# A change to a kernel

A Trainium2 kernel in raw Bass. Each change is traced through the code before it is run; then its result is given, and at the end why.

## The inputs

The reference program's inputs, by name, type and shape:

~~~text
x: float32 [4, 1024, 256]
ctx_1024: float32 [4, 64, 256]
L0_attn_W_qkv: float32 [256, 768]
L0_attn_b_qkv: float32 [768]
L0_attn_W_out: float32 [256, 256]
L0_attn_b_out: float32 [256]
L0_xattn_Wq: float32 [256, 256]
L0_xattn_bq: float32 [256]
L0_xattn_Wk: float32 [256, 256]
L0_xattn_bk: float32 [256]
L0_xattn_Wv: float32 [256, 256]
L0_xattn_bv: float32 [256]
L0_xattn_Wo: float32 [256, 256]
L0_xattn_bo: float32 [256]
L0_ffn_W_fc: float32 [1024, 256]
L0_ffn_ln_w: float32 [1024]
L0_ffn_ln_b: float32 [1024]
L0_ffn_W_proj: float32 [256, 1024]
~~~

## The kernel

This version passes the check below. Parts that the changes do not touch are left out, as marked.

~~~python
from contextlib import ExitStack
import concourse.bass as bass
from concourse import mybir
F32 = mybir.dt.float32
BF16 = mybir.dt.bfloat16
F32R = mybir.dt.float32r
ALU = mybir.AluOpType
ACT = mybir.ActivationFunctionType
AX = mybir.AxisListType
P = 128
B, S, E = 4, 1024, 256
H, D = 16, 16
CTX = 64
F = 1024
T = B * S
CH = 512
NCH = T // CH
BLK = CH // P
KT = E // P
HG = 4
NG = H // HG
GROUPS = B * NG
KB = S // P
QC = S // CH
MSLOTS = 66
UNITS = QC * KB
MAXT = UNITS * 4
SLOTS_Q = (0, 0, 1, 1, 0, 2)
SLOTS_K = (0, 1, 0, 1, 2, 0)
STACK = len(SLOTS_Q) * D
ROWS = STACK + 3
GROUP_LOADS = 16 * (2 * len(SLOTS_Q) + 1)
HT = F // P
PAIRS = H // 2
LN_EPS = 1e-5
ABS_EPS = 1e-6
X_T2, X_Q2, X_S, X_PT, X_PV, X_O2, X_OUT, X_T3 = 0, 2, (4, 12), (8, 16), 20, 22, (24, 25), 26
X_TILES = 28
X_BEFORE = [sum(i % 4 == r for i in X_OUT) for r in range(4)]
C_LOADS = 16 * (2 * KT + 7 + 9)
O_WRITES = 16 * (HG + 1)
PREP_STEPS = 2 + 2 * B + 2 + 4 + 2
SQ = QC * CH * H // P
def max_slot(t):
    return t + (t >= 8) + (t >= 40)
M_SLOTS = (41, 8)
def is_score(i):
    return any(s <= i < s + BLK for s in X_S)
def frees_before(i):
    return sum(1 for j in range(i % 4, i, 4) if not is_score(j))
X_USES = [frees_before(X_TILES + (r - X_TILES) % 4) for r in range(4)]
def free_count(c, i):
    return c * X_USES[i % 4] + frees_before(i) + X_BEFORE[i % 4]
def done_count(c, i):
    missing = sum(j <= i for j in X_OUT) if isinstance(c, int) and c == NCH - 1 else 0
    return X_TILES * c + i + 1 + len(X_OUT) - missing
def x1_count(c, k):
    r = X_OUT[k] % 4
    return c * X_USES[r] + X_BEFORE[r]
def build(nc, x, ctxT, wqkv, bqk, bv, wout, bout, wqT, bq2, wkT, bk2, wvT, bv2, woT, bo2,
          wfcT, lnw, lnb, wpT, ident_in, head_mask_in, half_mask_in, out):
    qk_scratch = nc.dram_tensor("qk_scratch", (3, 2 * E, T), BF16, kind="Internal").ap()
    v_scratch = nc.dram_tensor("v_scratch", (B, NG, P, KB, P), F32, kind="Internal").ap()
    m_scratch = nc.dram_tensor("m_scratch", (2 * GROUPS, 3, HG, CH), BF16, kind="Internal").ap()
    o_scratch = nc.dram_tensor("o_scratch", (NCH, E, CH), F32, kind="Internal").ap()
    s_scratch = nc.dram_tensor("s_scratch", (B, H, QC, CH), F32, kind="Internal").ap()
    r_scratch = nc.dram_tensor("r_scratch", (B, H, QC, CH), F32, kind="Internal").ap()
# ... lines 68 to 70 left out
    with ctx:
        def sb(name, shape, dt=F32, where=ctx):
            return where.enter_context(nc.sbuf_tensor(name, shape, dt))
        def sem(name):
            return ctx.enter_context(nc.semaphore(name))
        ps = ctx.enter_context(nc.psum_tensor("ps", [P, 8, 512], F32))
        ident = sb("ident", [P, P])
        ident_b = sb("ident_b", [P, P], BF16)
        head_mask = sb("head_mask", [P, 8])
# ... lines 80 to 88 left out
        b_o2 = sb("b_o2", [P, E])
        ln_w = sb("ln_w", [P, HT])
        ln_b = sb("ln_b", [P, HT])
        w_out = sb("w_out", [P, KT, E])
        w_q2 = sb("w_q2", [P, KT, E])
        w_o2 = sb("w_o2", [P, KT, E])
        t_fc = sb("t_fc", [P, KT, F])
        t_p = sb("t_p", [P, HT, E])
        b_f = sb("b_f", [P, E])
        s_c = sb("s_c", [P, B, SQ])
# ... lines 99 to 109 left out
        w_fc = sb("w_fc", [P, KT, F], F32, ab)
        w_p = sb("w_p", [P, HT, E], F32, ab)
        w_qkv = sb("w_qkv", [P, KT, 3 * E], F32, ab)
        w_k2 = sb("w_k2", [P, KT, E], F32, ab)
# ... lines 114 to 141 left out
        x1_b = sb("x1_b", [P, BLK, E])
        x2 = sb("x2", [P, BLK, E])
        x2_f = sb("x2_f", [P, 2, BLK, E])
        xn_1 = sb("xn_1", [P, BLK, E])
        xn_2 = sb("xn_2", [P, BLK, E])
        xn2T = sb("xn2T", [P, KT, CH])
        xn3T = sb("xn3T", [P, 2, KT, CH])
        q2T = sb("q2T", [P, KT, CH])
        kcur = sb("kcur", [P, KT * 8 * CTX])
        vcur = sb("vcur", [P, PAIRS, 2 * D])
        nmx = sb("nmx", [P, 2, 8])
        pe_ = sb("pe_", [P, BLK, CH])
        pT = sb("pT", [P, 2, 4, CH])
        psum = sb("psum", [P, 2, 8])
        rsum = sb("rsum", [P, 2, 8])
        o2T = sb("o2T", [P, KT, CH])
        gl = sb("gl", [P, 2, F])
        fstats = sb("fstats", [P, 2, 2, 6])
        fmv = sb("fmv", [P, 2, 2])
        fveps = sb("fveps", [P, 2])
        frstd = sb("frstd", [P, 2])
        xhat = sb("xhat", [P, BLK, F])
        fT = sb("fT", [P, 2, 2, CH])
        xo = sb("xo", [P, BLK, E])
        a_weights = sem("a_weights")
        c_weights = sem("c_weights")
        const_set = sem("const_set")
        ident_b_set = sem("ident_b_set")
        ones_set = sem("ones_set")
        abs_summed = sem("abs_summed")
        x_loaded = sem("x_loaded")
        stats_done = sem("stats_done")
        mv_ready = sem("mv_ready")
        veps_done = sem("veps_done")
        rstd_ready = sem("rstd_ready")
        xn_ready = sem("xn_ready")
        tr_done = sem("tr_done")
        xT_copied = sem("xT_copied")
        v_mm_done = sem("v_mm_done")
        v_copied = sem("v_copied")
# ... lines 182 to 226 left out
        frstd_ready = sem("frstd_ready")
        xhat_done = sem("xhat_done")
        hT_done = sem("hT_done")
        xh_high = sem("xh_high")
        fh_ready = sem("fh_ready")
        ft_ready = sem("ft_ready")
        acc_done = sem("acc_done")
        out_added = sem("out_added")
        out_written = sem("out_written")
        block = ctx.enter_context(nc.Block())
        @block.sync
        def _(sp):
            for n, (t, d) in enumerate(((ident, ident_in), (w_qkv, wqkv.rearrange("(k p) n -> p k n", p=P)),
                                        (b_qk, bqk), (b_v, bv.partition_broadcast(P)))):
                sp.dma_start(t[:], d).then_inc(a_weights, 16)
# ... lines 242 to 252 left out
            def load_group(b, g):
                for slots, base, dst in ((SLOTS_Q, 0, Qs[g]), (SLOTS_K, E, Ks[g])):
                    for i, part in enumerate(slots):
                        rows = qk_scratch[part, base + g * HG * D:base + (g + 1) * HG * D, bass.ts(b, S)]
                        sp.dma_start(dst[i * D:(i + 1) * D, :, :],
                                     rows.rearrange("(j d) t -> d j t", d=D)).then_inc(group_loaded[g], 16)
                sp.dma_start(Vs[g][:], v_scratch[b, g]).then_inc(group_loaded[g], 16)
# ... lines 260 to 270 left out
            def m_rows(f, g, qc):
                sp.wait_ge(m_copied, f + 1)
                sp.dma_start(m_scratch[f].rearrange("s j (k q) -> (s j k) q", q=P), mt[:]).then_inc(m_written, 16)
                sp.wait_ge(m_written, 16 * (f + 1))
                sp.dma_start(Qs[g][STACK:ROWS, :, qc * CH:(qc + 1) * CH], m_scratch[f]).then_inc(m_loaded, 16)
            def sums(scratch, b):
                return scratch[b].rearrange("h c (s q) -> (h c s) q", q=SQ)
            def r_write(b):
                sp.dma_start(sums(r_scratch, b), s_c[:, b, :]).then_inc(r_written, 16)
            def o_write(G, b, g, qc):
                sp.wait_ge(o_copied, 2 * G + qc + 1)
                for j in range(HG):
                    rows = slice((g * HG + j) * D, (g * HG + j + 1) * D)
                    sp.dma_start(o_scratch[b * QC + qc, rows, :], ot[32 * j:32 * j + D, :]).then_inc(o_written, 16)
                sp.dma_start(s_scratch[b, g * HG:(g + 1) * HG, qc, :], ot[D:P:2 * D, :]).then_inc(o_written, 16)
            m_rows(0, 0, 0)
            def phase_b(b, last):
                for g in range(NG):
                    G = b * NG + g
# ... lines 290 to 305 left out
            def load_o(b, qc):
                sp.dma_start(on_raw[:], o_scratch[b * QC + qc].rearrange("(k p) t -> p k t", p=P)).then_inc(on_loaded, 16)
                for k in range(KT):
                    sp.dma_start(r_raw[:, k, :], r_scratch[b, k * 8:(k + 1) * 8, qc, None, :].broadcast_to([8, D, CH])
                                 ).then_inc(on_loaded, 16)
            def load_xc(c):
                sp.dma_start(x_in[:], x_v[c]).then_inc(xc_loaded, 16)
# ... lines 313 to 321 left out
            def write_out(c):
                sp.wait_ge(out_added, 2 * c + 2)
                sp.dma_start(out_v[c], xo[:]).then_inc(out_written, 16)
            def phase_c(c, b, qc, first=False, last=False):
                if not last:
                    sp.wait_ge(o_normed, c + 1)
                    load_o(b, qc)
                    sp.wait_ge(xb_ready, c + 1)
                    load_xc(c + 1)
                if not first:
                    write_out(c - 2)
# ... lines 333 to 346 left out
        def _(pool):
# ... lines 348 to 353 left out
            def make_rstd(n, par=0):
                pool.wait_ge(mv_ready, n + 1)
                pool.tensor_tensor(veps[:, par], mv[:, par, :, 1], eps[:], ALU.add).then_inc(veps_done, 1)
                pool.wait_ge(veps_done, n + 1)
                pool.tensor_tensor(rstd[:, par], veps[:, par], mhalf[:], ALU.pow).then_inc(rstd_ready, 1)
            def part3(c, m):
                pool.wait_ge(part2_done, 4 * c + m + 1)
                pool.tensor_tensor(parts[:, m, 2, :], rest[:, m % 2, :], parts[:, m, 1, :],
                                   ALU.subtract).then_inc(parts_ready, 1)
# ... lines 363 to 384 left out
            def f_rstd(c, blk):
                n = BLK * c + blk
                s = blk % 2
                pool.wait_ge(fmv_ready, n + 1)
                pool.tensor_tensor(fveps[:, s:s + 1], fmv[:, s, 1:2], eps[:, 0:1], ALU.add).then_inc(fveps_done, 1)
                pool.wait_ge(fveps_done, n + 1)
                pool.tensor_tensor(frstd[:, s:s + 1], fveps[:, s:s + 1], mhalf[:, 0:1], ALU.pow).then_inc(frstd_ready, 1)
            def x_plus_b(c):
                pool.wait_ge(xc_loaded, 16 * (c + 1))
                pool.tensor_tensor(x_b[:], x_in[:], b_out[:, None, :].broadcast_to([P, BLK, E]),
                                   ALU.add).then_inc(xb_ready, 1)
            def normalise(c):
                pool.wait_ge(on_loaded, 16 * (1 + KT) * (c + 1))
                pool.tensor_tensor(onT[:], on_raw[:], r_raw[:], ALU.mult).then_inc(o_normed, 1)
            def probabilities(c, m, blk):
                n = 8 * c + 4 * m + blk
                pool.wait_ge(rsum_done, n + 1)
                p = pe_[:, blk, :].rearrange("p (h t) -> p h t", h=8)
                pool.tensor_tensor(p, p, rsum[:, blk % 2, :, None].broadcast_to([P, 8, CTX]), ALU.mult).then_inc(p_ready, 1)
            def x1_plus_b(c):
                for k in range(2):
                    pool.wait_ge(x_free[X_OUT[k] % 4], x1_count(c, k))
                pool.tensor_tensor(x1_b[:], x1[:], b_o2[:, None, :].broadcast_to([P, BLK, E]),
                                   ALU.add).then_inc(x1b_ready, 1)
            def x2_plus_b(c, c_min):
                if c_min >= 2:
                    pool.wait_ge(out_added, 2 * (c - 1))
                for i in (X_O2, X_O2 + 1):
                    pool.wait_ge(x_free[i % 4], free_count(c, i) + 1)
                pool.tensor_tensor(x2_f[:, c_min % 2], x2[:], b_f[:, None, :].broadcast_to([P, BLK, E]),
                                   ALU.add).then_inc(x2_kept, 1)
            pool.wait_ge(c_weights, C_LOADS)
            pool.wait_ge(prep_done, PREP_STEPS)
            normalise(0)
            x_plus_b(0)
            make_rstd(NCH)
            def phase_c(c, c_min=2, last=False):
                def ffn(blk):
                    if c_min >= 1:
                        f_rstd(c - 1, blk)
                x1_plus_b(c)
                if not last:
                    x_plus_b(c + 1)
                    normalise(c + 1)
                for m in range(KT):
                    for blk in range(BLK):
                        probabilities(c, m, blk)
                ffn(0)
                ffn(1)
                make_rstd(NCH + 2 * c + 1, 1)
                ffn(2)
                ffn(3)
                if not last:
                    make_rstd(NCH + 2 * c + 2)
                x2_plus_b(c, c_min)
            phase_c(0, 0)
            phase_c(1, 1)
            with pool.Fori(1, B - 1) as b:
                phase_c(2 * b, 2)
                phase_c(2 * b + 1, 3)
            phase_c(NCH - 2, 2)
            phase_c(NCH - 1, 3, last=True)
            for blk in range(BLK):
                f_rstd(NCH - 1, blk)
        @block.scalar
        def _(act):
            for h in range(2):
                for k in range(KT):
# ... lines 453 to 460 left out
            act.wait_ge(a_weights, 16 * 4)
            act.activation(ident_b[:], ident[:], ACT.Copy).then_inc(ident_b_set, 1)
            def xT_copy(c, par):
                for k in range(KT):
                    act.wait_ge(tr_done, 2 * c + k + 1)
                    act.activation(xnT_a[:, par, k, :], ps[:, k, :], ACT.Copy).then_inc(xT_copied, 1)
            def part1(c, m):
                act.wait_ge(qk_mm_done, 4 * c + m + 1)
                if m == 0:
                    act.wait_ge(parts_written, 16 * 4 * c)
                act.activation(parts[:, m, 0, :], ps[:, 4 + m, :], ACT.Identity,
                               bias=b_qk[:, m:m + 1]).then_inc(part1_done, 1)
            def part2(c, m):
                act.wait_ge(rest_done, 4 * c + m + 1)
                act.activation(parts[:, m, 1, :], rest[:, m % 2, :], ACT.Copy).then_inc(part2_done, 1)
# ... lines 476 to 499 left out
            def m_copy(f, qc):
                act.wait_ge(m_transposed, f + 1)
                act.wait_ge(m_written, 16 * f)
                act.activation(mt[:], ps[:, 5 + M_SLOTS[qc] % 3, :].bitcast(BF16)[0:48, 0:P], ACT.Copy).then_inc(m_copied, 1)
            def exps(U, par):
                for h in range(2):
                    act.wait_ge(st_done, 2 * U + h + 1)
                    act.activation(prob[:, par, h].rearrange("p a q -> p (a q)"),
                                   ps[:, 2 * h:2 * h + 2, :].rearrange("p a q -> p (a q)"),
                                   ACT.Exp).then_inc(exp_done, 1)
# ... lines 510 to 512 left out
            def phase_b(b, last):
                for g in range(NG):
                    G = b * NG + g
                    end = last and g == NG - 1
                    for s in range(UNITS):
                        U = G * UNITS + s
# ... lines 519 to 522 left out
                        if not (end and s == UNITS - 1):
                            act.wait_ge(pv_done, U)
                            exps(U + 1, (s + 1) % 2)
                        if s % KB == KB - 1:
                            qc = s // KB
                            act.wait_ge(pv_done, U + 1)
                            act.wait_ge(o_written, O_WRITES * (2 * G + qc))
                            act.activation(ot[:], ps[:, 4, :], ACT.Copy).then_inc(o_copied, 1)
            phase_b(0, False)
            with act.Fori(1, B - 1) as b:
                phase_b(b, False)
            phase_b(B - 1, True)
            def x_ready(c, i):
                act.wait_ge(x_done, done_count(c, i))
            def x_copy(c, i, dst, done=None):
                x_ready(c, i)
                act.activation(dst, ps[:, i % 4, :], ACT.Copy).then_inc(done or x_free[i % 4], 1)
            def gelu(c, blk):
                act.wait_ge(fc_done, BLK * c + blk + 1)
                act.wait_ge(xhat_done, BLK * c + max(blk - 1, 0))
                r = 4 + 2 * (blk % 2)
                act.activation(gl[:, blk % 2, :], ps[:, r:r + 2, :].rearrange("p a q -> p (a q)"),
                               ACT.Gelu).then_inc(gelu_done, 1)
            def ft_high(c, t):
                act.wait_ge(hT_done, HT * c + t + 1)
                act.activation(fT[:, t % 2, 0, :].bitcast(F32R), ps[:, 4 + t % 2, :], ACT.Identity,
                               scale=ln_w[:, t:t + 1]).then_inc(fh_ready, 1)
            def c_exp(c, m, blk):
                act.wait_ge(nmx_done, 8 * c + 4 * m + blk + 1)
                i = X_S[m] + blk
                for h in range(8):
                    a = act.activation(pe_[:, blk, h * CTX:(h + 1) * CTX], ps[:, i % 4, h * CTX:(h + 1) * CTX], ACT.Exp,
                                       bias=nmx[:, blk % 2, h:h + 1])
                a.then_inc(exp2_done, 1)
            def keys_and_values(b):
                act.activation(kcur[:], kbd[:, b], ACT.Copy).then_inc(kv_copied, 1)
                act.activation(vcur[:], vbd[:, b], ACT.Copy).then_inc(kv_copied, 1)
            def phase_c(c, b, c_min=2, last=False):
                def second(f, *a):
                    if c_min >= 2:
                        f(c - 2, *a)
                def first(f, *a):
                    if c_min >= 1:
                        f(c - 1, *a)
                def pT_copy(m, blk):
                    i = X_PT[m] + blk
                    x_ready(c, i)
                    act.activation(pT[:, m, :, blk * P:(blk + 1) * P],
                                   ps[:, i % 4, :].rearrange("p (r q) -> p r q", r=4),
                                   ACT.Copy).then_inc(x_free[i % 4], 1)
                for t in range(3):
                    second(ft_high, t)
                for k in range(KT):
                    x_copy(c, X_T2 + k, xn2T[:, k, :])
                second(ft_high, 3)
                for m in range(KT):
                    x_ready(c, X_Q2 + m)
                    act.activation(q2T[:, m, :], ps[:, (X_Q2 + m) % 4, :], ACT.Identity,
                                   scale=float(D) ** -0.5, bias=b_q2[:, m:m + 1]).then_inc(x_free[(X_Q2 + m) % 4], 1)
                c_exp(c, 0, 0)
                second(ft_high, 4)
                c_exp(c, 0, 1)
                second(ft_high, 5)
                c_exp(c, 0, 2)
                pT_copy(0, 0)
                c_exp(c, 0, 3)
                pT_copy(0, 1)
                second(ft_high, 6)
                pT_copy(0, 2)
                pT_copy(0, 3)
                c_exp(c, 1, 0)
                c_exp(c, 1, 1)
                second(ft_high, 7)
                c_exp(c, 1, 2)
                c_exp(c, 1, 3)
                pT_copy(1, 0)
                pT_copy(1, 1)
                first(gelu, 0)
                first(gelu, 1)
                pT_copy(1, 2)
                pT_copy(1, 3)
                for k in range(KT):
                    x_copy(c, X_PV + k, o2T[:, k, :])
                first(gelu, 2)
                if not last:
                    keys_and_values(b)
                first(gelu, 3)
                for k in range(KT):
                    x_copy(c, X_T3 + k, xn3T[:, 0, k, :].bitcast(F32R), xh_high)
            act.wait_ge(prep_done, PREP_STEPS)
            keys_and_values(0)
            phase_c(0, 0, 0)
            phase_c(1, 1, 1)
            with act.Fori(1, B - 1) as b:
                phase_c(2 * b, b)
                phase_c(2 * b + 1, b + 1)
            phase_c(NCH - 2, B - 1)
            phase_c(NCH - 1, None, last=True)
            for t in range(HT):
                ft_high(NCH - 2, t)
            for blk in range(BLK):
                gelu(NCH - 1, blk)
            for t in range(HT):
                ft_high(NCH - 1, t)
        @block.vector
        def _(dve):
            dve.memset(vx[:, :, :, D:32], float(E) ** 0.5).then_inc(ones_set, 1)
            def ln_stats(n, src, par=0):
                for blk in range(BLK):
                    i = dve.bn_stats(stats[:, par, blk, :], src[:, blk, :])
                i.then_inc(stats_done, 1)
                dve.wait_ge(stats_done, n + 1)
                dve.tensor_copy(touch[:], stats[:, par, 0, 0:1])
                for blk in range(BLK):
                    i = dve.bn_aggr(mv[:, par, blk, :], stats[:, par, blk, :])
                i.then_inc(mv_ready, 1)
            def ln_apply(n, src, dst, par=0):
                dve.wait_ge(rstd_ready, n + 1)
                for blk in range(BLK):
                    i = dve.tensor_scalar(dst[:, blk, :], src[:, blk, :], mv[:, par, blk, 0:1], rstd[:, par, blk:blk + 1],
                                          ALU.subtract, ALU.mult)
                i.then_inc(xn_ready, 1)
            def a_stats(c):
                dve.wait_ge(x_loaded, 16 * (c + 1))
                ln_stats(c, xa)
            def a_apply(c):
                dve.wait_ge(tr_done, 2 * c)
                ln_apply(c, xa, xn_a)
            def v_copy(c):
                dve.wait_ge(v_written, 16 * NG * c)
                for i in range(2):
                    dve.wait_ge(v_mm_done, 2 * c + i + 1)
                    dve.tensor_tensor(vx[:, 2 * i:2 * i + 2, :, 0:D],
                                      ps[:, 2 + i, :].rearrange("p (b h d) -> p b h d", b=2, h=H),
                                      b_v[:].rearrange("p (b h d) -> p b h d", b=1, h=H).broadcast_to([P, 2, H, D]),
                                      ALU.add).then_inc(v_copied, 1)
            def rest1(c, m):
                dve.wait_ge(parts_ready, 4 * c + max(m - 1, 0))
                dve.wait_ge(part1_done, 4 * c + m + 1)
                dve.scalar_tensor_tensor(out=rest[:, m % 2, :], in0=ps[:, 4 + m, :], scalar=b_qk[:, m:m + 1],
                                         in1=parts[:, m, 0, :], op0=ALU.add, op1=ALU.subtract).then_inc(rest_done, 1)
            def phase_a(c, last):
                if not last:
                    a_stats(c + 1)
                v_copy(c)
                if not last:
                    a_apply(c + 1)
                for m in range(4):
                    rest1(c, m)
# ... lines 672 to 679 left out
            def reduce_tile(G, t):
                dve.wait_ge(max_mm_done, MAXT * G + t + 1)
                qc, i = divmod(t, MAXT // 2)
                dve.tensor_reduce(maxes[:, qc, i // 2, i % 2:i % 2 + 1], ps[:, 5 + max_slot(t) % 3, :], AX.X,
                                  ALU.max).then_inc(max_reduced, 1)
# ... lines 685 to 702 left out
            def max_pass(G, splits=True):
                for t in range(MAXT):
                    reduce_tile(G, t)
                    if t % (MAXT // 2) < 5:
                        if t >= MAXT // 2:
                            split_max(2 * G, 0, t - MAXT // 2)
                        elif splits:
                            split_max(2 * G - 1, 1, t)
            max_pass(0, False)
            def phase_b(b, last):
                for g in range(NG - 1 if last else NG):
                    max_pass(b * NG + g + 1)
# ... lines 715 to 720 left out
            def reciprocals(n, lo, hi):
                dve.wait_ge(s_loaded, 16 * hi)
                dve.reciprocal(s_c[:, lo:hi, :], s_c[:, lo:hi, :]).then_inc(recip_done, 1)
# ... lines 724 to 727 left out
            for m in range(KT):
                src = ps[:, 5, m * B * CTX:(m + 1) * B * CTX].rearrange("p (b t) -> p b t", b=B)
                for h in range(8):
                    i = dve.tensor_scalar(kbd[:, :, (m * 8 + h) * CTX:(m * 8 + h + 1) * CTX], src, b_k2[:, m:m + 1], head_mask[:, h:h + 1],
                                          ALU.add, ALU.mult)
            i.then_inc(prep_done, 1)
# ... lines 734 to 757 left out
            for i, (w, ternary) in enumerate(((w_fc, t_fc), (w_p, t_p))):
# ... lines 759 to 766 left out
                dve.wait_ge(prep_done, n)
            dve.tensor_tensor(vx[:, 0:2].rearrange("p b h d -> p (b h d)").rearrange("p (t c) -> p t c", t=HT),
                              ln_b[:, :, None].broadcast_to([P, HT, P]),
                              ones[:, None, :].broadcast_to([P, HT, P]), ALU.mult).then_inc(prep_done, 1)
            n += 1
            dve.wait_ge(prep_mm, 5)
# ... lines 773 to 775 left out
            def x_ready(c, i):
                dve.wait_ge(x_done, done_count(c, i))
            def add_tile(c, i, dst, src, k):
                x_ready(c, i)
                dve.tensor_tensor(dst[:, 2 * k:2 * k + 2, :], ps[:, i % 4, :].rearrange("p (b e) -> p b e", b=2),
                                  src[:, 2 * k:2 * k + 2, :], ALU.add).then_inc(x_free[i % 4], 1)
            def x_sums(c, m, blk):
                n = 8 * c + 4 * m + blk
                dve.wait_ge(exp2_done, n + 1)
                dve.tensor_reduce(psum[:, blk % 2, :], pe_[:, blk, :].rearrange("p (h t) -> p h t", h=8), AX.X,
                                  ALU.add).then_inc(psum_done, 1)
            def x_recip(c, m, blk, first):
                n = 8 * c + 4 * m + blk
                if not first or 4 * m + blk >= 2:
                    dve.wait_ge(p_ready, n - 1)
                dve.wait_ge(psum_done, n + 1)
                dve.reciprocal(rsum[:, blk % 2, :], psum[:, blk % 2, :]).then_inc(rsum_done, 1)
            def scores(c, m, blk, first):
# ... lines 794 to 796 left out
                k = blk % 2
                if not first or 4 * m + blk >= 2:
                    dve.wait_ge(exp2_done, 8 * c + 4 * m + blk - 1)
                dve.tensor_reduce(nmx[:, k, :], s, AX.X, ALU.max, negate=True).then_inc(nmx_done, 1)
                if blk:
                    x_sums(c, m, blk - 1)
                    x_recip(c, m, blk - 1, first)
            def f_stats(c, blk):
                n = BLK * c + blk
                k = blk % 2
                dve.wait_ge(gelu_done, n + 1)
                for h in range(2):
                    i = dve.bn_stats(fstats[:, k, h, :], gl[:, k, h * 512:(h + 1) * 512])
                i.then_inc(fstats_done, 1)
                dve.wait_ge(fstats_done, n + 1)
                dve.tensor_copy(touch[:], fstats[:, k, 0, 0:1])
                dve.bn_aggr(fmv[:, k, :], fstats[:, k, :, :]).then_inc(fmv_ready, 1)
            def f_apply(c, blk):
                k = blk % 2
                dve.wait_ge(frstd_ready, BLK * c + blk + 1)
                dve.tensor_scalar(xhat[:, blk, :], gl[:, k, :], fmv[:, k, 0:1], frstd[:, k:k + 1],
                                  ALU.subtract, ALU.mult).then_inc(xhat_done, 1)
            def x1_half(c, k):
                r = X_OUT[k] % 4
                dve.wait_ge(x_done, (k + 1) if isinstance(c, int) and c == 0 else done_count(c - 1, X_OUT[k]))
                dve.tensor_tensor(x1[:, 2 * k:2 * k + 2, :], ps[:, r, :].rearrange("p (b e) -> p b e", b=2),
                                  x_b[:, 2 * k:2 * k + 2, :], ALU.add).then_inc(x_free[r], 1)
            def x1_stats(c):
                for k in range(2):
                    dve.wait_ge(x_free[X_OUT[k] % 4], x1_count(c, k))
                ln_stats(NCH + 2 * c, x1)
            def ft_low(c, t):
                dve.wait_ge(fh_ready, HT * c + t + 1)
                dve.scalar_tensor_tensor(out=fT[:, t % 2, 1, :].bitcast(F32R), in0=ps[:, 4 + t % 2, :],
                                         scalar=ln_w[:, t:t + 1], in1=fT[:, t % 2, 0, :],
                                         op0=ALU.mult, op1=ALU.subtract).then_inc(ft_ready, 1)
            def x3_low(c):
                for k in range(KT):
                    i = X_T3 + k
                    dve.wait_ge(xh_high, KT * c + k + 1)
                    dve.tensor_tensor(xn3T[:, 1, k, :].bitcast(F32R), ps[:, i % 4, :], xn3T[:, 0, k, :],
                                      ALU.subtract).then_inc(x_free[i % 4], 1)
            def f_out(c, par):
                dve.wait_ge(acc_done, c + 1)
                dve.wait_ge(x2_kept, c + 1)
                dve.wait_ge(out_written, 16 * c)
                for i in range(2):
                    dve.tensor_tensor(xo[:, 2 * i:2 * i + 2, :], ps[:, 6 + i, :].rearrange("p (b e) -> p b e", b=2),
                                      x2_f[:, par, 2 * i:2 * i + 2, :], ALU.add).then_inc(out_added, 1)
            dve.wait_ge(xb_ready, 1)
            for k in range(2):
                x1_half(0, k)
            x1_stats(0)
            def phase_c(c, c_min=2, last=False):
                def second(f, *a):
                    if c_min >= 2:
                        f(c - 2, *a)
                def first(f, *a):
                    if c_min >= 1:
                        f(c - 1, *a)
                fresh = c_min == 0
                ln_apply(NCH + 2 * c, x1, xn_1)
                for t in range(2, 4):
                    second(ft_low, t)
                scores(c, 0, 0, fresh)
                scores(c, 0, 1, fresh)
                second(ft_low, 4)
                scores(c, 0, 2, fresh)
                second(ft_low, 5)
                scores(c, 0, 3, fresh)
                if fresh:
                    reciprocals(1, B - 1, B)
                x_sums(c, 0, 3)
                x_recip(c, 0, 3, fresh)
                second(ft_low, 6)
                scores(c, 1, 0, fresh)
                scores(c, 1, 1, fresh)
                second(ft_low, 7)
                scores(c, 1, 2, fresh)
                second(f_out, c_min % 2)
                scores(c, 1, 3, fresh)
                x_sums(c, 1, 3)
                x_recip(c, 1, 3, fresh)
                first(f_stats, 0)
                first(f_apply, 0)
                first(f_stats, 1)
                first(f_apply, 1)
                dve.wait_ge(x1b_ready, c + 1)
                if not fresh:
                    dve.wait_ge(x2_kept, c)
                for k in range(2):
                    add_tile(c, X_O2 + k, x2, x1_b, k)
                for i in (X_O2, X_O2 + 1):
                    dve.wait_ge(x_free[i % 4], free_count(c, i) + 1)
                ln_stats(NCH + 2 * c + 1, x2, 1)
                first(f_stats, 2)
                ln_apply(NCH + 2 * c + 1, x2, xn_2, 1)
                first(f_apply, 2)
                first(f_stats, 3)
                if not last:
                    dve.wait_ge(xb_ready, c + 2)
                    x1_half(c + 1, 0)
                first(f_apply, 3)
                if not last:
                    x1_half(c + 1, 1)
                    x1_stats(c + 1)
                first(ft_low, 0)
                x3_low(c)
                first(ft_low, 1)
            phase_c(0, 0)
            phase_c(1, 1)
            with dve.Fori(1, B - 1) as b:
                phase_c(2 * b, 2)
                phase_c(2 * b + 1, 3)
            phase_c(NCH - 2, 2)
            phase_c(NCH - 1, 3, last=True)
            for t in range(2, HT):
                ft_low(NCH - 2, t)
            f_out(NCH - 2, 0)
            for blk in range(BLK):
                f_stats(NCH - 1, blk)
                f_apply(NCH - 1, blk)
            for t in range(HT):
                ft_low(NCH - 1, t)
            f_out(NCH - 1, 1)
        @block.tensor
        def _(pe):
            def mm(o, lhsT, rhs, k, n, **kw):
                return pe.matmul(o, lhsT, rhs, start=(k == 0), stop=(k == n - 1), **kw)
            def a_transpose(c):
                pe.wait_ge(xn_ready, c + 1)
                pe.wait_ge(xT_copied, 2 * c)
                for k in range(KT):
                    for blk in range(BLK):
                        i = pe.transpose(ps[:, k, blk * P:(blk + 1) * P], xn_a[:, blk, k * P:(k + 1) * P], ident[:])
                    i.then_inc(tr_done, 1)
            def a_v(c, par):
                pe.wait_ge(xT_copied, 2 * c + 2)
                pe.wait_ge(v_copied, 2 * c)
                for blk in range(BLK):
                    for k in range(KT):
                        i = mm(ps[:, 2 + blk // 2, (blk % 2) * E:(blk % 2 + 1) * E],
                               xnT_a[:, par, k, blk * P:(blk + 1) * P], w_qkv[:, k, 2 * E:3 * E], k, KT)
                    if blk % 2:
                        i.then_inc(v_mm_done, 1)
            def a_qk(c, m, par, first):
                if not first:
                    pe.wait_ge(rest_done, 4 * c + m - 3)
                for k in range(KT):
                    i = mm(ps[:, 4 + m, :], w_qkv[:, k, m * P:(m + 1) * P], xnT_a[:, par, k, :], k, KT)
                i.then_inc(qk_mm_done, 1)
            def phase_a(c, par, last=False):
                first = isinstance(c, int) and c == 0
                a_v(c, par)
                a_qk(c, 0, par, first)
                if not last:
                    a_transpose(c + 1)
                for m in range(1, 4):
                    a_qk(c, m, par, first)
# ... lines 956 to 964 left out
            def prepare(n):
                if n == 0:
# ... lines 967 to 969 left out
                    for m in range(KT):
                        for k in range(KT):
                            i = mm(ps[:, 5, m * B * CTX:(m + 1) * B * CTX].rearrange("p (b t) -> p b t", b=B),
                                   w_k2[:, k, m * P:(m + 1) * P], ctx_dup[:, k, :, 0, :], k, KT)
                elif n <= 2:
                    for b in (2 * n - 2, 2 * n - 1):
                        for k in range(KT):
                            i = mm(ps[:, 5 + n, (b % 2) * E:(b % 2 + 1) * E],
                                   ctx_dup[:, k, b, :, :].rearrange("p c t -> p (c t)"), w_v2[:, k, :], k, KT)
                elif n == 4:
                    pe.wait_ge(prep_done, PREP_STEPS - 1)
                    lb = vx[:, 0:2].rearrange("p b h d -> p (b h d)")
                    for t in range(HT):
                        i = mm(ps[:, 6, 0:E], lb[:, t * P:(t + 1) * P], t_p[:, t, :], t, HT)
                else:
                    pe.wait_ge(abs_summed, 2)
# ... lines 986 to 1000 left out
            def max_tile(G, g, t, first=False):
                qc, i = divmod(t, MAXT // 2)
                j, blk, half = i // 8, (i % 8) // 2, i % 2
                q0 = qc * CH + blk * P
                slot_free(G, max_slot(t), first)
                pe.matmul(ps[:, 5 + max_slot(t) % 3, :], Qs[g][0:STACK, j, q0:q0 + P],
                          Ks[g][0:STACK, j, half * 512:(half + 1) * 512], start=True, stop=True).then_inc(max_mm_done, 1)
# ... lines 1008 to 1042 left out
            def phase_b(b, last):
                for g in range(NG):
                    G = b * NG + g
                    end = last and g == NG - 1
                    g1 = (g + 1) % NG
                    for s in range(UNITS):
                        U = G * UNITS + s
# ... lines 1050 to 1080 left out
            def x_bank(c, i):
                before = i - 4
                if is_score(before):
                    m = 0 if before < X_S[1] else 1
                    pe.wait_ge(exp2_done, 8 * c + 4 * m + before - X_S[m] + 1)
                else:
                    pe.wait_ge(x_free[i % 4], free_count(c, i))
                return i % 4
            def pair_of_blocks(r, t, lhs, w):
                for h in range(2):
                    blk = 2 * t + h
                    for k in range(KT):
                        n = mm(ps[:, r, h * E:(h + 1) * E], lhs[:, k, blk * P:(blk + 1) * P], w[:, k, :], k, KT)
                n.then_inc(x_done, 1)
            def transposes(c, i, xn):
                for k in range(KT):
                    r = x_bank(c, i + k)
                    for blk in range(BLK):
                        n = pe.transpose(ps[:, r, blk * P:(blk + 1) * P], xn[:, blk, k * P:(k + 1) * P], ident[:])
                    n.then_inc(x_done, 1)
            def ready(c, i):
                pe.wait_ge(x_free[i % 4], free_count(c, i) + 1)
            def q2(c):
                for k in range(KT):
                    ready(c, X_T2 + k)
                for m in range(KT):
                    r = x_bank(c, X_Q2 + m)
                    for k in range(KT):
                        n = mm(ps[:, r, :], w_q2[:, k, m * P:(m + 1) * P], xn2T[:, k, :], k, KT)
                    n.then_inc(x_done, 1)
            def x_scores(c, m, blocks):
# ... lines 1112 to 1120 left out
                              start=True, stop=True).then_inc(x_done, 1)
            def x_pT(c, m, blocks):
                for blk in blocks:
                    r = x_bank(c, X_PT[m] + blk)
                    pe.wait_ge(p_ready, 8 * c + 4 * m + blk + 1)
                    for pr in range(4):
                        n = pe.transpose(ps[:, r, pr * P:(pr + 1) * P], pe_[:, blk, pr * P:(pr + 1) * P], ident[:])
                    n.then_inc(x_done, 1)
            def x_values(c):
                for m in range(KT):
                    for blk in range(BLK):
                        ready(c, X_PT[m] + blk)
                    r = x_bank(c, X_PV + m)
                    for pr in range(4):
                        n = pe.matmul(ps[32 * pr:32 * pr + 32, r, :], vcur[:, 4 * m + pr, :], pT[:, m, pr, :],
                                      start=True, stop=True)
                    n.then_inc(x_done, 1)
            def fc(c, blk):
                if blk == 0:
                    for i in (X_T3, X_T3 + 1):
                        ready(c, i)
                    pe.wait_ge(ft_ready, HT * c)
                elif blk == 1:
                    pe.wait_ge(out_added, 2 * c)
                else:
                    pe.wait_ge(gelu_done, BLK * c + blk - 1)
                for h in range(2):
                    for n, (part, k) in enumerate((part, k) for part in range(2) for k in range(KT)):
                        i = mm(ps[:, 4 + 2 * (blk % 2) + h, :], xn3T[:, part, k, blk * P:(blk + 1) * P].bitcast(F32R),
                               t_fc[:, k, h * 512:(h + 1) * 512].bitcast(F32R), n, 2 * KT)
                i.then_inc(fc_done, 1)
            def f_tile(c, t):
                if t < HT:
                    if t == 0:
                        pe.wait_ge(xhat_done, BLK * (c + 1))
                    elif t >= 2:
                        pe.wait_ge(ft_ready, HT * c + t - 1)
                    for blk in range(BLK):
                        i = pe.transpose(ps[:, 4 + t % 2, blk * P:(blk + 1) * P], xhat[:, blk, t * P:(t + 1) * P], ident[:])
                    i.then_inc(hT_done, 1)
                if t >= 1:
                    pe.wait_ge(ft_ready, HT * c + t)
                    for blk in range(BLK):
                        for part in range(2):
                            i = pe.matmul(ps[:, 6 + blk // 2, (blk % 2) * E:(blk % 2 + 1) * E],
                                          fT[:, (t - 1) % 2, part, blk * P:(blk + 1) * P].bitcast(F32R),
                                          t_p[:, t - 1, :].bitcast(F32R),
                                          start=(t == 1 and blk % 2 == 0 and part == 0), stop=(t == HT and part == 1),
                                          skip_group_check=True)
                    if t == HT:
                        i.then_inc(acc_done, 1)
            def phase_c(c, c_min=2, last=False):
                def second(f, *a):
                    if c_min >= 2:
                        f(c - 2, *a)
                def first(f, *a):
                    if c_min >= 1:
                        f(c - 1, *a)
                for t in range(3):
                    second(f_tile, t)
                pe.wait_ge(xn_ready, NCH + 2 * c + 1)
                transposes(c, X_T2, xn_1)
                second(f_tile, 3)
                q2(c)
                x_scores(c, 0, (0, 1))
                second(f_tile, 4)
                x_scores(c, 0, (2, 3))
                second(f_tile, 5)
                x_pT(c, 0, (0, 1))
                second(f_tile, 6)
                x_pT(c, 0, (2, 3))
                x_scores(c, 1, (0, 1))
                second(f_tile, 7)
                x_scores(c, 1, (2, 3))
                second(f_tile, 8)
                first(fc, 0)
                x_pT(c, 1, (0, 1))
                first(fc, 1)
                x_pT(c, 1, (2, 3))
                x_values(c)
                first(fc, 2)
                for k in range(KT):
                    ready(c, X_PV + k)
                for t in range(2):
                    pair_of_blocks(x_bank(c, X_O2 + t), t, o2T, w_o2)
                first(fc, 3)
                if not last:
                    pe.wait_ge(o_normed, c + 2)
                    for t in range(2):
                        pair_of_blocks(x_bank(c, X_OUT[t]), t, onT, w_out)
                pe.wait_ge(xn_ready, NCH + 2 * c + 2)
                transposes(c, X_T3, xn_2)
            pe.wait_ge(o_normed, 1)
            for t in range(2):
                pair_of_blocks(X_OUT[t] % 4, t, onT, w_out)
            phase_c(0, 0)
            phase_c(1, 1)
            with pe.Fori(2, NCH - 1) as c:
                phase_c(c)
            phase_c(NCH - 1, last=True)
            for t in range(HT + 1):
                f_tile(NCH - 2, t)
            for blk in range(BLK):
                fc(NCH - 1, blk)
            for t in range(HT + 1):
                f_tile(NCH - 1, t)
def kernel(x, ctx_1024, L0_attn_W_qkv, L0_attn_b_qkv, L0_attn_W_out, L0_attn_b_out,
           L0_xattn_Wq, L0_xattn_bq, L0_xattn_Wk, L0_xattn_bk, L0_xattn_Wv, L0_xattn_bv, L0_xattn_Wo, L0_xattn_bo,
           L0_ffn_W_fc, L0_ffn_ln_w, L0_ffn_ln_b, L0_ffn_W_proj):
    import numpy as np
    import concourse.bacc as bacc
    from concourse.bass_utils import run_bass_kernel_spmd
    def columns(v):
        return np.asarray(v).reshape(-1, P).T
    rows = np.arange(P)[:, None]
    arrays = {
        "x": np.asarray(x).reshape(T, E),
        "ctxT": np.asarray(ctx_1024).reshape(B * CTX, E).T,
        "wqkv": L0_attn_W_qkv, "bqk": columns(np.asarray(L0_attn_b_qkv)[:2 * E]), "bv": np.asarray(L0_attn_b_qkv)[2 * E:],
        "wout": L0_attn_W_out, "bout": L0_attn_b_out,
        "wqT": np.asarray(L0_xattn_Wq).T, "bq2": columns(L0_xattn_bq),
        "wkT": np.asarray(L0_xattn_Wk).T, "bk2": columns(L0_xattn_bk),
        "wvT": np.asarray(L0_xattn_Wv).T, "bv2": L0_xattn_bv,
        "woT": np.asarray(L0_xattn_Wo).T, "bo2": L0_xattn_bo,
        "wfcT": np.asarray(L0_ffn_W_fc).T, "lnw": columns(L0_ffn_ln_w), "lnb": columns(L0_ffn_ln_b),
        "wpT": np.asarray(L0_ffn_W_proj).T,
        "ident": np.eye(P, dtype=np.float32),
        "head_mask": (rows // D == np.arange(8)[None]).astype(np.float32),
        "half_mask": (rows // CTX == np.arange(2)[None]).astype(np.float32),
    }
    arrays = {f"in_{n}": np.ascontiguousarray(a) for n, a in arrays.items()}
    nc = bacc.Bacc("TRN2", target_bir_lowering=False, num_devices=1)
    args = [nc.dram_tensor(n, a.shape, mybir.dt.from_np(a.dtype), kind="ExternalInput").ap() for n, a in arrays.items()]
    out = nc.dram_tensor("out", (T, E), F32, kind="ExternalOutput").ap()
    build(nc, *args, out)
    r = run_bass_kernel_spmd(nc, [arrays], core_ids=[0])
    return r.results[0]["out"].reshape(B, S, E)
~~~

## The check

Each version is built for the chip and then run in the instruction-level simulator with its race detector on. The run must end, and the outputs must be finite and agree with the reference within bounds. A version can fail by a data race, a semaphore race, a deadlock, NaN or inf, wrong values, a read of memory that it has not written, or a refusal by the build. The simulator fills memory that was never written with NaN and refuses most reads of bytes that still belong to an earlier tile.

## Change 1, to the kernel above

~~~diff
--- before.py
+++ after.py
@@ -40,6 +40,7 @@
 C_LOADS = 16 * (2 * KT + 7 + 9)
 O_WRITES = 16 * (HG + 1)
 PREP_STEPS = 2 + 2 * B + 2 + 4 + 2
+TAIL = ((1, 2), (3,), (4, 5), (6, 7))
 SQ = QC * CH * H // P
 def max_slot(t):
     return t + (t >= 8) + (t >= 40)
@@ -161,6 +162,7 @@
         fveps = sb("fveps", [P, 2])
         frstd = sb("frstd", [P, 2])
         xhat = sb("xhat", [P, BLK, F])
+        xhat_last = pT[:].rearrange("p m r q -> p (m r q)").rearrange("p (b f) -> p b f", b=BLK)
         fT = sb("fT", [P, 2, 2, CH])
         xo = sb("xo", [P, BLK, E])
         a_weights = sem("a_weights")
@@ -429,10 +431,9 @@
                 for m in range(KT):
                     for blk in range(BLK):
                         probabilities(c, m, blk)
-                ffn(0)
-                ffn(1)
+                for blk in range(3):
+                    ffn(blk)
                 make_rstd(NCH + 2 * c + 1, 1)
-                ffn(2)
                 ffn(3)
                 if not last:
                     make_rstd(NCH + 2 * c + 2)
@@ -537,10 +538,10 @@
             def x_copy(c, i, dst, done=None):
                 x_ready(c, i)
                 act.activation(dst, ps[:, i % 4, :], ACT.Copy).then_inc(done or x_free[i % 4], 1)
-            def gelu(c, blk):
+            def gelu(c, blk, base=4):
                 act.wait_ge(fc_done, BLK * c + blk + 1)
                 act.wait_ge(xhat_done, BLK * c + max(blk - 1, 0))
-                r = 4 + 2 * (blk % 2)
+                r = base + 2 * (blk % 2)
                 act.activation(gl[:, blk % 2, :], ps[:, r:r + 2, :].rearrange("p a q -> p (a q)"),
                                ACT.Gelu).then_inc(gelu_done, 1)
             def ft_high(c, t):
@@ -570,7 +571,7 @@
                     act.activation(pT[:, m, :, blk * P:(blk + 1) * P],
                                    ps[:, i % 4, :].rearrange("p (r q) -> p r q", r=4),
                                    ACT.Copy).then_inc(x_free[i % 4], 1)
-                for t in range(3):
+                for t in range(1, 3):
                     second(ft_high, t)
                 for k in range(KT):
                     x_copy(c, X_T2 + k, xn2T[:, k, :])
@@ -604,9 +605,10 @@
                 for k in range(KT):
                     x_copy(c, X_PV + k, o2T[:, k, :])
                 first(gelu, 2)
+                first(gelu, 3)
                 if not last:
                     keys_and_values(b)
-                first(gelu, 3)
+                first(ft_high, 0)
                 for k in range(KT):
                     x_copy(c, X_T3 + k, xn3T[:, 0, k, :].bitcast(F32R), xh_high)
             act.wait_ge(prep_done, PREP_STEPS)
@@ -618,10 +620,10 @@
                 phase_c(2 * b + 1, b + 1)
             phase_c(NCH - 2, B - 1)
             phase_c(NCH - 1, None, last=True)
-            for t in range(HT):
-                ft_high(NCH - 2, t)
             for blk in range(BLK):
-                gelu(NCH - 1, blk)
+                for t in TAIL[blk]:
+                    ft_high(NCH - 2, t)
+                gelu(NCH - 1, blk, 0)
             for t in range(HT):
                 ft_high(NCH - 1, t)
         @block.vector
@@ -811,10 +813,10 @@
                 dve.wait_ge(fstats_done, n + 1)
                 dve.tensor_copy(touch[:], fstats[:, k, 0, 0:1])
                 dve.bn_aggr(fmv[:, k, :], fstats[:, k, :, :]).then_inc(fmv_ready, 1)
-            def f_apply(c, blk):
+            def f_apply(c, blk, dst=xhat):
                 k = blk % 2
                 dve.wait_ge(frstd_ready, BLK * c + blk + 1)
-                dve.tensor_scalar(xhat[:, blk, :], gl[:, k, :], fmv[:, k, 0:1], frstd[:, k:k + 1],
+                dve.tensor_scalar(dst[:, blk, :], gl[:, k, :], fmv[:, k, 0:1], frstd[:, k:k + 1],
                                   ALU.subtract, ALU.mult).then_inc(xhat_done, 1)
             def x1_half(c, k):
                 r = X_OUT[k] % 4
@@ -881,6 +883,8 @@
                 first(f_apply, 0)
                 first(f_stats, 1)
                 first(f_apply, 1)
+                first(f_stats, 2)
+                first(f_apply, 2)
                 dve.wait_ge(x1b_ready, c + 1)
                 if not fresh:
                     dve.wait_ge(x2_kept, c)
@@ -889,9 +893,6 @@
                 for i in (X_O2, X_O2 + 1):
                     dve.wait_ge(x_free[i % 4], free_count(c, i) + 1)
                 ln_stats(NCH + 2 * c + 1, x2, 1)
-                first(f_stats, 2)
-                ln_apply(NCH + 2 * c + 1, x2, xn_2, 1)
-                first(f_apply, 2)
                 first(f_stats, 3)
                 if not last:
                     dve.wait_ge(xb_ready, c + 2)
@@ -900,6 +901,7 @@
                 if not last:
                     x1_half(c + 1, 1)
                     x1_stats(c + 1)
+                ln_apply(NCH + 2 * c + 1, x2, xn_2, 1)
                 first(ft_low, 0)
                 x3_low(c)
                 first(ft_low, 1)
@@ -910,12 +912,13 @@
                 phase_c(2 * b + 1, 3)
             phase_c(NCH - 2, 2)
             phase_c(NCH - 1, 3, last=True)
-            for t in range(2, HT):
-                ft_low(NCH - 2, t)
+            for blk in range(BLK):
+                for t in TAIL[blk]:
+                    if t > 1:
+                        ft_low(NCH - 2, t)
+                f_stats(NCH - 1, blk)
+                f_apply(NCH - 1, blk, xhat_last)
             f_out(NCH - 2, 0)
-            for blk in range(BLK):
-                f_stats(NCH - 1, blk)
-                f_apply(NCH - 1, blk)
             for t in range(HT):
                 ft_low(NCH - 1, t)
             f_out(NCH - 1, 1)
@@ -1135,28 +1138,30 @@
                         n = pe.matmul(ps[32 * pr:32 * pr + 32, r, :], vcur[:, 4 * m + pr, :], pT[:, m, pr, :],
                                       start=True, stop=True)
                     n.then_inc(x_done, 1)
-            def fc(c, blk):
+            def fc(c, blk, base=4):
                 if blk == 0:
                     for i in (X_T3, X_T3 + 1):
                         ready(c, i)
-                    pe.wait_ge(ft_ready, HT * c)
+                    if base:
+                        pe.wait_ge(ft_ready, HT * c)
                 elif blk == 1:
-                    pe.wait_ge(out_added, 2 * c)
+                    if base:
+                        pe.wait_ge(out_added, 2 * c)
                 else:
                     pe.wait_ge(gelu_done, BLK * c + blk - 1)
                 for h in range(2):
                     for n, (part, k) in enumerate((part, k) for part in range(2) for k in range(KT)):
-                        i = mm(ps[:, 4 + 2 * (blk % 2) + h, :], xn3T[:, part, k, blk * P:(blk + 1) * P].bitcast(F32R),
+                        i = mm(ps[:, base + 2 * (blk % 2) + h, :], xn3T[:, part, k, blk * P:(blk + 1) * P].bitcast(F32R),
                                t_fc[:, k, h * 512:(h + 1) * 512].bitcast(F32R), n, 2 * KT)
                 i.then_inc(fc_done, 1)
-            def f_tile(c, t):
+            def f_tile(c, t, src=xhat):
                 if t < HT:
                     if t == 0:
                         pe.wait_ge(xhat_done, BLK * (c + 1))
                     elif t >= 2:
                         pe.wait_ge(ft_ready, HT * c + t - 1)
                     for blk in range(BLK):
-                        i = pe.transpose(ps[:, 4 + t % 2, blk * P:(blk + 1) * P], xhat[:, blk, t * P:(t + 1) * P], ident[:])
+                        i = pe.transpose(ps[:, 4 + t % 2, blk * P:(blk + 1) * P], src[:, blk, t * P:(t + 1) * P], ident[:])
                     i.then_inc(hT_done, 1)
                 if t >= 1:
                     pe.wait_ge(ft_ready, HT * c + t)
@@ -1176,7 +1181,7 @@
                 def first(f, *a):
                     if c_min >= 1:
                         f(c - 1, *a)
-                for t in range(3):
+                for t in range(1, 3):
                     second(f_tile, t)
                 pe.wait_ge(xn_ready, NCH + 2 * c + 1)
                 transposes(c, X_T2, xn_1)
@@ -1199,15 +1204,16 @@
                 x_pT(c, 1, (2, 3))
                 x_values(c)
                 first(fc, 2)
+                first(fc, 3)
                 for k in range(KT):
                     ready(c, X_PV + k)
                 for t in range(2):
                     pair_of_blocks(x_bank(c, X_O2 + t), t, o2T, w_o2)
-                first(fc, 3)
                 if not last:
                     pe.wait_ge(o_normed, c + 2)
                     for t in range(2):
                         pair_of_blocks(x_bank(c, X_OUT[t]), t, onT, w_out)
+                first(f_tile, 0)
                 pe.wait_ge(xn_ready, NCH + 2 * c + 2)
                 transposes(c, X_T3, xn_2)
             pe.wait_ge(o_normed, 1)
@@ -1218,12 +1224,13 @@
             with pe.Fori(2, NCH - 1) as c:
                 phase_c(c)
             phase_c(NCH - 1, last=True)
+            for blk in range(BLK):
+                for t in TAIL[blk]:
+                    f_tile(NCH - 2, t)
+                fc(NCH - 1, blk, 0)
+            f_tile(NCH - 2, HT)
             for t in range(HT + 1):
-                f_tile(NCH - 2, t)
-            for blk in range(BLK):
-                fc(NCH - 1, blk)
-            for t in range(HT + 1):
-                f_tile(NCH - 1, t)
+                f_tile(NCH - 1, t, xhat_last)
 def kernel(x, ctx_1024, L0_attn_W_qkv, L0_attn_b_qkv, L0_attn_W_out, L0_attn_b_out,
            L0_xattn_Wq, L0_xattn_bq, L0_xattn_Wk, L0_xattn_bk, L0_xattn_Wv, L0_xattn_bv, L0_xattn_Wo, L0_xattn_bo,
            L0_ffn_W_fc, L0_ffn_ln_w, L0_ffn_ln_b, L0_ffn_W_proj):
~~~

### Trace

1. Hunks in order.
- `TAIL` is a new constant holding f_tile indices 1 to 7 in four groups.
- `xhat_last` is a [P, 4, 1024] view of `pT`.
- Pool: `ffn(2)` moves ahead of `make_rstd(NCH + 2 * c + 1, 1)`.
- ACT: `gelu` takes `base`, choosing PSUM banks 0-3 or 4-7. `ft_high` t=0 moves to the end of the previous phase, and `gelu` 3 moves before `keys_and_values`. The tail interleaves `ft_high(NCH-2)` with `gelu(NCH-1, blk, 0)`.
- DVE: `f_apply` takes `dst`. Block 2's stats and apply move before `add_tile`, and `ln_apply` for `xn_2` moves after `x1_stats`. The tail is interleaved and `f_out(NCH-2, 0)` follows the block loop.
- PE: `fc` takes `base` and skips two waits when it is 0. `f_tile` takes `src`, t=0 moves to the end of the previous phase, fc 3 moves before the X_O2 tiles, and the tail is interleaved.

2. View shape. `pT` holds 2*4*512 = 4096 floats per partition, and `xhat_last` needs 4*1024 = 4096. The merge `(m r q)` is contiguous. `dst[:, blk, :]` and `src[:, blk, ...]` index it as they index `xhat`, and dim 0 remains the partitions. No SBUF is added.

3. Pool against DVE, phase c. Pool runs f_rstd 0, 1, 2, make_rstd(2c+1), f_rstd 3, make_rstd(2c+2). DVE runs f_stats 0, 1, 2, ln_stats(2c+1), f_stats 3, ln_stats(2c+2), which is the same order. DVE's `f_apply(2)` blocks on `frstd_ready`, and Pool gives it after f_stats 2 with no x2 input. No cycle arises.

4. Does f_stats 2 now stall DVE on something that needs DVE later? It needs gelu 2, which waits for `fc_done` of block 2 and `xhat_done` >= 4(c-1)+1, that is f_apply 0. On PE, fc 2 follows `x_values` and needs gelu 0; fc 3 needs `gelu_done` 4(c-1)+2. ACT places gelu 0 and 1 before `pT_copy(1, 2)`, then runs the PV copies, gelu 2 and gelu 3. Gelu 3 needs f_apply 1. All these producers come earlier, and X_O2 does not depend on f_apply 2.

5. The moved `ln_apply`. ln_stats(2c+2) is now issued before ln_apply(2c+1). Parity separates them: `mv[:, 1]`, `rstd[:, 1]` against parity 0. `stats_done` and `mv_ready` still rise in n order. `xn_ready` rises for 2c+1 here, then 2c+2 at the next phase's first `ln_apply`, matching PE's waits. The `x2` it reads is next written by the following phase's `add_tile`.

6. New f_tile 0 position: PE order is fc 3, X_O2, X_OUT, f_tile(c-1, 0), X_T3. It waits `xhat_done, BLK * (c + 1)` with c-1, i.e. 4c, meaning f_apply 0-3 are done. Could f_apply 3 need X_T3? DVE needs X_O2 for ln_stats, X_OUT[0] for `x1_half(c + 1, 0)`, then applies block 3; both tiles precede f_tile 0 on PE. `ft_high` 0 precedes the X_T3 copies on ACT, and `ft_low` 0 precedes `x3_low` on DVE. The orders agree.

7. Bank 4 at that moment: fc 2 wrote banks 4,5 and gelu 2 read them. `xhat_done` 4c follows gelu 2 and gelu 3, so banks 4-7 have been evacuated. `fT[:, 0]` was last read by f_tile(c-2, 7), earlier on PE; `hT_done` passes that order to ACT, since matmuls complete in program order, as the Trainium skill's TensorE page states.

8. Phase boundary. DVE ends with `first(ft_low, 1)`, needing ft_high 1 and f_tile 1 from the next phase's start. f_tile 1 waits `ft_ready` +1, supplied by ft_low 0, already issued. f_tile 2 transposes at +1, then its matmul waits +2, which ft_low 1 gives. First use: phase 1 handles f_tile(0, 0), phase 2 handles t=1..8. A middle case is phase 5 with f_tile(4, 0), then phase 6 with 1..8. Last: phase 7 handles f_tile(6, 0), and the tail handles 1..8. No t is repeated or lost, and `hT_done` reaches 8(c+1) per chunk.

9. Tail banks. fc(7, 0, 0) writes banks 0,1. Their last tiles are 20 and 21, since X_OUT is skipped when last. PE passed `ready(c, X_PV + k)` after the ACT copies. fc(7, 1, 0) writes banks 2,3, last holding X_T3 tiles 26 and 27. At block 0 `ready(c, i)` waits for `x3_low`, which follows the ACT copy through `xh_high`. Blocks 2 and 3 wait `gelu_done` 29 and 30, so the earlier gelus have read those banks. Chunk 6's f_tile meanwhile owns 4-7.

10. The skipped waits: `ft_ready, HT * c` protected banks 4,5 and `out_added, 2 * c` protected 6,7. fc no longer touches them, but f_tile(7, t) does. f_tile(7, 0) waits `xhat_done` 32; DVE's f_apply(7, 3) follows ft_low(6, 6) and (6, 7), so banks 4,5 are free. f_tile(7, 1) restarts bank 6. Has f_out(6) read it? Its matmul first waits `ft_ready` 57, raised by ft_low(7, 0), issued after `f_out(NCH - 2, 0)`. The Trainium skill gives VectorE strict FIFO with the pipe drained between ops unless not held; both ops read PSUM from partition 0, and `ft_low` also waits on `fh_ready`, with gelu-side work behind it. The increment therefore comes after f_out's reads.

11. Tail cycle check.
- PE: f1, f2, fc0, f3, fc1, f4, f5, fc2, f6, f7, fc3, f8.
- ACT: h1, h2, g0, h3, g1, h4, h5, g2, h6, h7, g3.
- DVE: l1, l2, apply0, l3, apply1, l4, l5, apply2, l6, l7, apply3, f_out(6).
f4's matmul needs l4's predecessor l3, after apply0, which needs g0 and fc0, both earlier. f5's matmul needs l4, after apply1, from fc1. f7's matmul needs l6, after apply2, from fc2. g2 needs apply0, g3 needs apply1. f8 needs l7, and l7 needs only h7. f_out(6) needs f8. Every edge points backwards.

12. Tail buffers. `xhat` is still read by f_tile(6, 1..7) while f_apply(7, *) runs; the destination is `pT`, so no clash. `pT` was last read by x_values(7); fc(7, 0) follows it on PE, and `fc_done` to gelu to f_stats to f_rstd orders the DVE write after. All 4096 floats are written before `xhat_done` 32 releases f_tile(7, 0). `gl[:, k]`: gelu(7, 0) and (7, 1) wait 28, gelu(7, 2) waits 29, gelu(7, 3) waits 30, so f_apply of the earlier holder is done.

13. `xn3T` and `kcur`: X_T3 still follows fc 3 on PE, so ACT's rewrite through `x_done` follows the reads. `keys_and_values` still follows the PV copies, hence x_values. The left-out `scores` and `x_scores` bodies and sync lines are not altered; f_out(6) is later but `write_out` waits on `out_added`.

14. Weighing: no fault was found. The riskiest access is f_tile(7, 1) restarting banks 6,7 after fc lost its `out_added` wait; `pe.wait_ge(ft_ready, HT * c + t)` closes it because ft_low(7, 0) follows f_out(6). The forecast is a pass.

Verdict before the run: it passes the check (chance of passing: 88 in 100).

### Result

The version passed the check.

## Why change 1 passed

A near version failed with a data race:

~~~text
RaceCondition: Single-core race (core 0)
WRITE(xhat) without proper synchronization with prior op READ(xhat) which is PE instruction #4826, but this WRITE is only synchronized with PE instructions through #4825.
Prior Instruction I-14497 :  PE Matmult wait:S[ft_ready]>=50 out=[dt.float32@ps_set+2560:[[4096, 128], [1, 128]]] in=[dt.float32@ident_set:[[128, 128], [1, 128]], dt.float32@xhat_set+384:[[4096, 128], [1, 128]]] start_tensor_calc=True stop_tensor_calc=True is_transpose=True tile_size=(128, 128) tile_position=(0, 0) 
[cut]
~~~

From that version to this one:

~~~diff
--- before.py
+++ after.py
@@ -163,4 +163,5 @@
         frstd = sb("frstd", [P, 2])
         xhat = sb("xhat", [P, BLK, F])
+        xhat_last = pT[:].rearrange("p m r q -> p (m r q)").rearrange("p (b f) -> p b f", b=BLK)
         fT = sb("fT", [P, 2, 2, CH])
         xo = sb("xo", [P, BLK, E])
@@ -813,8 +814,8 @@
                 dve.tensor_copy(touch[:], fstats[:, k, 0, 0:1])
                 dve.bn_aggr(fmv[:, k, :], fstats[:, k, :, :]).then_inc(fmv_ready, 1)
-            def f_apply(c, blk):
+            def f_apply(c, blk, dst=xhat):
                 k = blk % 2
                 dve.wait_ge(frstd_ready, BLK * c + blk + 1)
-                dve.tensor_scalar(xhat[:, blk, :], gl[:, k, :], fmv[:, k, 0:1], frstd[:, k:k + 1],
+                dve.tensor_scalar(dst[:, blk, :], gl[:, k, :], fmv[:, k, 0:1], frstd[:, k:k + 1],
                                   ALU.subtract, ALU.mult).then_inc(xhat_done, 1)
             def x1_half(c, k):
@@ -917,5 +918,5 @@
                         ft_low(NCH - 2, t)
                 f_stats(NCH - 1, blk)
-                f_apply(NCH - 1, blk)
+                f_apply(NCH - 1, blk, xhat_last)
             f_out(NCH - 2, 0)
             for t in range(HT):
@@ -1154,5 +1155,5 @@
                                t_fc[:, k, h * 512:(h + 1) * 512].bitcast(F32R), n, 2 * KT)
                 i.then_inc(fc_done, 1)
-            def f_tile(c, t):
+            def f_tile(c, t, src=xhat):
                 if t < HT:
                     if t == 0:
@@ -1161,5 +1162,5 @@
                         pe.wait_ge(ft_ready, HT * c + t - 1)
                     for blk in range(BLK):
-                        i = pe.transpose(ps[:, 4 + t % 2, blk * P:(blk + 1) * P], xhat[:, blk, t * P:(t + 1) * P], ident[:])
+                        i = pe.transpose(ps[:, 4 + t % 2, blk * P:(blk + 1) * P], src[:, blk, t * P:(t + 1) * P], ident[:])
                     i.then_inc(hT_done, 1)
                 if t >= 1:
@@ -1230,5 +1231,5 @@
             f_tile(NCH - 2, HT)
             for t in range(HT + 1):
-                f_tile(NCH - 1, t)
+                f_tile(NCH - 1, t, xhat_last)
 def kernel(x, ctx_1024, L0_attn_W_qkv, L0_attn_b_qkv, L0_attn_W_out, L0_attn_b_out,
            L0_xattn_Wq, L0_xattn_bq, L0_xattn_Wk, L0_xattn_bk, L0_xattn_Wv, L0_xattn_bv, L0_xattn_Wo, L0_xattn_bo,
~~~

The easiest place to break was the tail, where PE interleaves `f_tile(NCH - 2, t)` with `fc(NCH - 1, blk, 0)`. `f_apply(7, 0)` can start once fc(7, 0), gelu and stats are done. On PE, f_tile(6, 3) to (6, 7) come after fc(7, 0) and still transpose `xhat`. The version keeps this right with `f_apply(NCH - 1, blk, xhat_last)`, a view of `pT`. Its last reader, x_values(7), precedes fc(7, 0) on PE, and the Trainium skill's TensorE page says matmuls complete in program order. So `fc_done`, through gelu, stats and rstd, orders the write.

The near version wrote `xhat[:, blk, :]`. Its message names the read: `wait:S[ft_ready]>=50` is 48 + 3 - 1, output 2560 is bank 5, and `xhat_set+384` is block 0, t = 3. That is the first transpose of f_tile(6, 3). The write is likely f_apply(7, 0), and #4825 likely the last matmul of fc(7, 0). The message supplies the rule: a write needs synchronization with the prior read.

The kernel before the change ran all of chunk 6's f_tile before fc(7, 0), so the same `fc_done` chain covered `xhat`.

The trace in hindsight. The forecast was right. Step 12 decided it: it put chunk 7's writes in `pT` and ordered them after x_values(7). Two details are false, and one reason in step 10 points the wrong way.

Step 12 says "`xhat` is still read by f_tile(6, 1..7) while f_apply(7, *) runs". f_tile(6, 1) and (6, 2) precede fc(7, 0) on PE, so only t = 3 to 7 can overlap; the message names t = 3.

Step 11 says "l7 needs only h7". Its own wait is `fh_ready`, but on DVE it also stands behind apply2, hence g2 and fc2. The graph stays acyclic.

Step 10 offers "both ops read PSUM from partition 0" as support. By the rule it cites, equal start quadrants leave a VectorE op not held, so this does not show that `ft_low` starts only after f_out has finished.

Step 13 touches the left-out `scores`, `x_scores` and sync lines. The run settles for the simulator the doubt of step 10 over banks 6,7; the chip was not run.

To carry over. When a tail interleaves one chunk's last reads of a buffer with the next chunk's production, find which reads come after the instruction whose semaphore releases the new write. If the write is redirected into another buffer, check that this buffer's last reader comes before that instruction.
